# A change to a kernel

A Trainium2 kernel in Tile for eight cores. Each change is traced through the code before it is run; then its result is given, and at the end why.

## The inputs

From the reference program:

~~~python
kernel_name = 'mk_macaron_d1_jaxref_r8_867f2d'
_drawn_inputs = setup_float32
def setup_float32(seed: int=0):
    np.random.seed(seed)
    _w = jnp.asarray
    def _L0_attn_setup():
        import jax, jax.numpy as jnp
        import numpy as np
        B, L, D = (2, 256, 128)
        H, HD = (16, 64)
        LD = 32
        key = jax.random.key(0)
        ks = jax.random.split(key, 6)
        s = lambda fan_in: 1.0 / np.sqrt(fan_in)
        x_bld = jax.random.normal(ks[0], (B, L, D), dtype=jnp.float32)
        Wq = jax.random.normal(ks[1], (D, H, HD), dtype=jnp.float32) * s(D)
        Wkv_down = jax.random.normal(ks[2], (D, LD), dtype=jnp.float32) * s(D)
        Wk_up = jax.random.normal(ks[3], (LD, H, HD), dtype=jnp.float32) * s(LD)
        Wv_up = jax.random.normal(ks[4], (LD, H, HD), dtype=jnp.float32) * s(LD)
        Wout = jax.random.normal(ks[5], (H, HD, D), dtype=jnp.float32) * s(H * HD)
        return {'x_bld': x_bld, 'Wq': Wq, 'Wkv_down': Wkv_down, 'Wk_up': Wk_up, 'Wv_up': Wv_up, 'Wout': Wout}
    _L0_attn_in = _L0_attn_setup()
    def _L0_ffn_setup():
        import jax, jax.numpy as jnp
        import numpy as np
        INT4_QMAX = 7.0
        def simulate_quantize_int4(w):
            scale = jnp.max(jnp.abs(w)) / INT4_QMAX
            q = jnp.clip(jnp.round(w / scale), -8.0, 7.0)
            return q * scale
        key = jax.random.key(0)
        k_x, k_w, k_bias, k_a, k_b = jax.random.split(key, 5)
        d_in, features, rank = (128, 128, 16)
        x = jax.random.normal(k_x, (4, 1024, d_in), dtype=jnp.float32)
        kernel = jax.random.normal(k_w, (d_in, features), dtype=jnp.float32)
        bias = jax.random.normal(k_bias, (features,), dtype=jnp.float32)
        a = jax.random.normal(k_a, (d_in, rank), dtype=jnp.float32) * (1.0 / np.sqrt(d_in))
        b = jax.random.normal(k_b, (rank, features), dtype=jnp.float32) * 0.01
        return {'x': x, 'kernel': kernel, 'bias': bias, 'a': a, 'b': b}
    _L0_ffn_in = _L0_ffn_setup()
    _d = {'L0_attn_x_bld': _L0_attn_in['x_bld'], 'L0_attn_Wq': _L0_attn_in['Wq'], 'L0_attn_Wkv_down': _L0_attn_in['Wkv_down'], 'L0_attn_Wk_up': _L0_attn_in['Wk_up'], 'L0_attn_Wv_up': _L0_attn_in['Wv_up'], 'L0_attn_Wout': _L0_attn_in['Wout'], 'L0_ffn_kernel': _L0_ffn_in['kernel'], 'L0_ffn_bias': _L0_ffn_in['bias'], 'L0_ffn_a': _L0_ffn_in['a'], 'L0_ffn_b': _L0_ffn_in['b']}
    _x0 = _d['L0_attn_x_bld']
    _d['L0_attn_x_bld'] = jax.random.normal(jax.random.fold_in(jax.random.key(0), 1), (16, 512, 128), dtype=_x0.dtype)
    del _x0
    return _d
def setup_float32(seed=0):
    import zlib
    import numpy as np
    out = dict(_drawn_inputs(seed))
    spreads = {}
    factors = {'L0_ffn_a': 8.0, 'L0_ffn_b': 8.0}
    for name, (base, spread) in spreads.items():
        noise = np.random.default_rng([zlib.crc32(name.encode()), seed]).standard_normal(out[name].shape)
        drawn = base * np.exp(spread * noise) if base else spread * noise
        out[name] = jnp.asarray(drawn.astype(out[name].dtype))
    for name, factor in factors.items():
        out[name] = (out[name] * factor).astype(out[name].dtype)
    return out
def setup_inputs():
    return {k: jnp.asarray(v).astype(jnp.bfloat16) for k, v in setup_float32(0).items()}
~~~

## The kernel

This version passes the check below.

~~~python
import concourse.bass as bass
from concourse import mybir
from concourse.libnrt import PhysicalAddress, get_dma_mask_from_physical, logical_to_physical_core_id
BF = mybir.dt.bfloat16
F32 = mybir.dt.float32
ALU = mybir.AluOpType
ACTF = mybir.ActivationFunctionType
AX = mybir.AxisListType
NT = 8
MAGIC = 12582912.0
R7 = 0.14285714924335479736328125
def input_shard_spec():
    return {"L0_attn_x_bld": (("core_a", "core_b", "hbm"), None, None)}
def kernel(tc, ins, outs):
    nc = tc.nc
    out = outs[0]
    x = ins["L0_attn_x_bld"]
    Wq, Wkv = ins["L0_attn_Wq"], ins["L0_attn_Wkv_down"]
    Wk, Wv, Wo = ins["L0_attn_Wk_up"], ins["L0_attn_Wv_up"], ins["L0_attn_Wout"]
    kern, bias, la, lb = ins["L0_ffn_kernel"], ins["L0_ffn_bias"], ins["L0_ffn_a"], ins["L0_ffn_b"]
    V, S, G, PE = nc.vector, nc.scalar, nc.gpsimd, nc.tensor
    with tc.sbuf_pool(name="cst", bufs=1) as cst, \
         tc.sbuf_pool(name="wk", bufs=2) as wk, \
         tc.sbuf_pool(name="pp", bufs=6) as pp, \
         tc.psum_pool(name="ps", bufs=2) as ps, \
         tc.psum_pool(name="py", bufs=2) as py, \
         tc.psum_pool(name="pm", bufs=2) as pm:
        def m_tile(shape, dt, name):
            return pm.tile(shape, dt, name=name, tag="m")
        x_sb = cst.tile([128, NT, 128], BF, name="x_sb")
        xv = x.rearrange("b (t p) d -> p (b t) d", p=128)
        kern_sb = cst.tile([128, 128], BF, name="kern_sb")
        wq_sb = cst.tile([128, 8, 128], BF, name="wq_sb")
        wk_sb = cst.tile([32, 8, 128], BF, name="wk_sb")
        a_sb = cst.tile([128, 16], BF, name="a_sb")
        b_sb = cst.tile([16, 128], BF, name="b_sb")
        wkv_sb = cst.tile([128, 32], BF, name="wkv_sb")
        bias_bc = cst.tile([128, 128], BF, name="bias_bc")
        wv_sb = cst.tile([32, 8, 128], BF, name="wv_sb")
        wo_sb = cst.tile([128, 8, 128], BF, name="wo_sb")
        nc.sync.dma_start(out=kern_sb[:], in_=kern[:, :])
        S.dma_start(out=x_sb[:, 0:4, :], in_=xv[:, 0:4, :])
        nc.sync.dma_start(out=a_sb[:], in_=la[:, :])
        S.dma_start(out=wk_sb[:], in_=Wk.rearrange("c (p two) k -> c p (two k)", two=2))
        S.preload_act_table_set("natural_log_exp_and_others")
        nc.sync.dma_start(out=b_sb[:], in_=lb[:, :])
        nc.sync.dma_start(out=wq_sb[:], in_=Wq.rearrange("d (p two) k -> d p (two k)", two=2))
        nc.sync.dma_start(out=wkv_sb[:], in_=Wkv[:, :])
        nc.sync.dma_start(out=bias_bc[:], in_=bias.rearrange("(o f) -> o f", o=1).to_broadcast((128, 128)))
        nc.sync.dma_start(out=x_sb[:, 4:8, :], in_=xv[:, 4:8, :])
        nc.sync.dma_start(out=wv_sb[:], in_=Wv.rearrange("c (p two) k -> c p (two k)", two=2))
        nc.sync.dma_start(out=wo_sb[:], in_=Wo.rearrange("(p two) k o -> (two k) p o", two=2))
        ones = cst.tile([128, 128], BF, name="ones")
        ident = cst.tile([128, 128], BF, name="ident")
        cen = cst.tile([128, 128], BF, name="cen")
        wkT = cst.tile([128, 8, 2, 32], BF, name="wkT")
        wkvZ = cst.tile([128, 640], BF, name="wkvZ")
        eps = cst.tile([128, 1], F32, name="eps")
        mhalf = cst.tile([128, 4], F32, name="mhalf")
        v1 = cst.tile([128, NT, 33], BF, name="v1")
        wvT = cst.tile([128, 8, 128], BF, name="wvT")
        recv = cst.tile([128, 8, NT, 128], BF, name="recv")
        warm = cst.tile([128, 512], BF, name="warm")
        V.memset(warm[:], 0.0)
        V.memset(ones[:], 1.0)
        G.memset(cen[:], -1.0 / 128)
        G.affine_select(out=ident[:], in_=ones[:], pattern=[[-1, 128]], base=0, channel_multiplier=1,
                        compare_op=ALU.is_equal, fill=0.0)
        G.affine_select(out=cen[:], in_=cen[:], pattern=[[-1, 128]], base=0, channel_multiplier=1,
                        compare_op=ALU.not_equal, fill=127.0 / 128)
        V.memset(wkT[:], 0.0)
        V.memset(wkvZ[:], 0.0)
        V.memset(eps[:], 1e-5)
        V.memset(v1[:], 1.0)
        V.memset(mhalf[:], -0.5)
        G.memset(wvT[:], 0.0)
        G.memset(recv[:, :, 6:8, :], 0.0)
        x1 = cst.tile([128, NT, 128], BF, name="x1")
        xpb = cst.tile([128, NT, 128], F32, name="xpb")
        x1nT = cst.tile([128, NT, 128], BF, name="x1nT")
        xT = cst.tile([128, NT, 128], BF, name="xT")
        latZ = cst.tile([128, NT, 4, 128], BF, name="latZ")
        lat4 = cst.tile([128, 4, 128], BF, name="lat4")
        wkv4 = cst.tile([128, 4, 32], BF, name="wkv4")
        G.memset(latZ[:, 4:8, :, :], 0.0)
        qT = cst.tile([128, 2, 4, 512], BF, name="qT")
        r_all = cst.tile([128, NT, 16], F32, name="r_all")
        weff = cst.tile([128, 128], BF, name="weff")
        wc = cst.tile([128, 128], BF, name="wc")
        hb = cst.tile([128, 128], BF, name="hb")
        wqk = cst.tile([128, 4, 128], BF, name="wqk")
        wvo = cst.tile([128, 4, 128], BF, name="wvo")
        yn_all = cst.tile([128, NT, 4, 4, 32], BF, name="yn_all")
        osb = cst.tile([128, NT, 128], BF, name="osb")
        def small(n):
            return cst.tile([128, 1], F32, name=n)
        def warm_up(n, cols=512):
            for _ in range(n):
                pz = py.tile([128, 512], F32, name="pz", tag="y")
                PE.matmul(pz[:, 0:cols], warm[:, 0:128], warm[:, 0:cols], start=True, stop=True)
        def stats(src, n, mv):
            st = wk.tile([128, 4, 6], F32, name="st")
            for i in range(n):
                V.bn_stats(out=st[:, i, :], in_=src[:, i, :])
            for i in range(n):
                V.bn_aggr(out=mv[:, i, :], in_=st[:, i, :])
        def rstd(mv, n, on_act):
            ve = wk.tile([128, 4], F32, name="ve")
            rs = wk.tile([128, 4], F32, name="rs")
            if on_act:
                S.activation(ve[:, 0:n], mv[:, 0:n, 1], ACTF.Ln, bias=eps[:])
                S.activation(rs[:, 0:n], ve[:, 0:n], ACTF.Exp, scale=-0.5)
            else:
                G.tensor_scalar(out=ve[:, 0:n], in0=mv[:, 0:n, 1], scalar1=1e-5, scalar2=None, op0=ALU.add)
                G.tensor_tensor(out=rs[:, 0:n], in0=ve[:, 0:n], in1=mhalf[:, 0:n], op=ALU.pow)
            return rs
        def new_mv():
            return wk.tile([128, 4, 2], F32, name="mv")
        def norm(src, mv, rs, i, dst):
            V.tensor_scalar(out=dst, in0=src, scalar1=mv[:, i, 0:1], scalar2=rs[:, i:i + 1],
                            op0=ALU.subtract, op1=ALU.mult)
        def ffn_psum(t, w, xt):
            pf = m_tile([128, 128], F32, "pf")
            PE.matmul(pf[:], xt, w[:], start=True, stop=True)
            return pf
        def put_x1(t, pf, rs):
            V.scalar_tensor_tensor(out=x1[:, t, :], in0=pf[:], scalar=rs, in1=xpb[:, t, :], op0=ALU.mult, op1=ALU.add)
        def q_psum(t):
            pq = m_tile([128, 4, 128], F32, "pq")
            for g in range(4):
                PE.matmul(pq[:, g, :], wqk[:, g, :], x1nT[:, t, :], start=(g == 0), stop=(g == 3), skip_group_check=True)
            return pq
        def lat_psum(t):
            pl = m_tile([128, 4, 128], F32, "pl")
            for j in range(4):
                PE.matmul(pl[:, j, :], wkvZ[:, j * 128:j * 128 + 128], x1nT[:, t, :], start=(j == 0), stop=(j == 3),
                          skip_group_check=True)
            return pl
        def v_proj(t):
            pvv = m_tile([128, 32], F32, "pvv")
            PE.matmul(pvv[:], x1nT[:, t, :], wkv_sb[:], start=True, stop=True)
            V.tensor_copy(v1[:, t, 0:32], pvv[:])
        def q_cols(t):
            return qT[:, t // 4, :, (t % 4) * 128:(t % 4) * 128 + 128]
        def bias_add(t0, n):
            G.tensor_tensor(out=xpb[:, t0:t0 + n, :], in0=x_sb[:, t0:t0 + n, :],
                            in1=hb[:].unsqueeze(1).to_broadcast((128, n, 128)), op=ALU.add)
        def weights_vo():
            pv = m_tile([128, 8, 32], BF, "pv")
            for i in range(8):
                PE.transpose(pv[:, i, :], wv_sb[:, i, :], ident[0:32, 0:32])
            for par in range(2):
                for hh in range(2):
                    V.tensor_copy(
                        wvT[hh * 64:hh * 64 + 64, par::2, par * 64 + hh * 32:par * 64 + hh * 32 + 32],
                        pv[hh * 64:hh * 64 + 64, par::2, :])
            yield
            po = m_tile([128, 4, 128], F32, "po")
            for i in range(8):
                PE.matmul(po[:, i // 2, :], wvT[:, i, :], wo_sb[:, i, :], start=(i == 0), stop=(i == 7),
                          skip_group_check=True)
            V.tensor_copy(wvo[:], po[:])
            yield
        def front1(t0):
            ts = slice(t0, t0 + 2)
            c0 = (t0 - 4) * 128
            pf = m_tile([128, 2, 128], F32, "pf2")
            for i in range(2):
                PE.matmul(pf[:, i, :], xT[:, t0 + i, :], wc[:], start=(i == 0), stop=(i == 1), skip_group_check=True)
            for i in range(2):
                put_x1(t0 + i, pf[:, i, :], rs4[:, t0 - 4 + i:t0 - 3 + i])
            yield
            mv = new_mv()
            stats(x1[:, ts, :], 2, mv)
            rs = rstd(mv, 2, False)
            yield
            yield
            xn = wk.tile([128, 2, 128], BF, name="xn4")
            for i in range(2):
                norm(x1[:, t0 + i, :], mv, rs, i, xn[:, i, :])
            yield
            pt2 = m_tile([128, 2, 128], BF, "pt2")
            for i in range(2):
                PE.transpose(pt2[:, i, :], xn[:, i, :], ident[:])
            V.tensor_copy(x1nT[:, ts, :], pt2[:])
            yield
            xf = x1nT[:, ts, :].rearrange("p t c -> p (t c)")
            pl = m_tile([128, 2, 128], F32, "pl4")
            PE.matmul(pl[:], wkv4[:].rearrange("p r c -> p (r c)"), xf, start=True, stop=True)
            V.tensor_copy(lat4[:, t0 - 4:t0 - 2, :], pl[:])
            for j in range(4):
                nc.sync.dma_start(out=latZ[32 * j:32 * j + 32, ts, j, :], in_=lat4[32 * j:32 * j + 32, t0 - 4:t0 - 2, :])
            yield
            for g in range(0, 4, 2):
                pq = m_tile([128, 2, 256], F32, "pq4")
                for i in range(2):
                    PE.matmul(pq[:, i, :], wqk[:, g + i, :], xf, start=(i == 0), stop=(i == 1), skip_group_check=True)
                V.tensor_copy(qT[:, 1, g:g + 2, c0:c0 + 256], pq[:])
                yield
            pvv = m_tile([128, 2, 32], F32, "pvv4")
            for i in range(2):
                PE.matmul(pvv[:, i, :], x1nT[:, t0 + i, :], wkv_sb[:], start=(i == 0), stop=(i == 1), skip_group_check=True)
            V.tensor_copy(v1[:, ts, 0:32], pvv[:])
            yield
        def tail(t, yn, last):
            pt = m_tile([128, 4, 128], BF, "pty")
            for g in range(4):
                PE.transpose(pt[:, g, :], yn[:, g, :, :].rearrange("p a c -> p (a c)"), ident[:])
            ynT = wk.tile([128, 4, 128], BF, name="ynT")
            V.tensor_copy(ynT[:], pt[:])
            yield
            po = m_tile([128, 128], F32, "pox")
            for g in range(4):
                PE.matmul(po[:], ynT[:, g, :], wvo[:, g, :], start=(g == 0), stop=(g == 3))
            x2 = wk.tile([128, 1, 128], BF, name="x2")
            V.tensor_tensor(out=x2[:, 0, :], in0=po[:], in1=x1[:, t, :], op=ALU.add)
            mv = new_mv()
            stats(x2, 1, mv)
            rs = rstd(mv, 1, last)
            yield
            x2b = wk.tile([128, 128], F32, name="x2b")
            pt3 = m_tile([128, 128], BF, "pt3")
            PE.transpose(pt3[:], x2[:, 0, :], ident[:])
            xT3 = wk.tile([128, 128], BF, name="xT3")
            V.tensor_copy(xT3[:], pt3[:])
            (V if last else G).tensor_tensor(out=x2b[:], in0=x2[:, 0, :], in1=hb[:], op=ALU.add)
            yield
            pf = ffn_psum(t, wc, xT3[:])
            V.scalar_tensor_tensor(out=osb[:, t, :], in0=pf[:], scalar=rs[:, 0:1], in1=x2b[:], op0=ALU.mult, op1=ALU.add)
            yield
        chunks = []
        for t in range(NT):
            for jp in range(2):
                kbs = [t % 4] + list(range(t % 4))
                for i, kb in enumerate(kbs):
                    chunks.append((t // 4, t % 4, jp, kb, i == 0, i == len(kbs) - 1))
        state = {}
        def emit_S(c):
            b, qt, jp, kb, first, last = c
            s = ps.tile([128, 2, 4, 128], F32, name="s")
            for jj in range(2):
                PE.matmul(s[:, jj, :, :], latZ[:, b * 4 + kb, jp * 2 + jj, :],
                          qT[:, b, :, qt * 128:qt * 128 + 128], start=True, stop=True)
            p = pp.tile([128, 2, 4, 128], BF, name="p")
            S.activation(p[:], s[:], ACTF.Exp, scale=0.125)
            if kb == qt:
                G.affine_select(out=p[:], in_=p[:], pattern=[[0, 8], [1, 128]], base=0, channel_multiplier=-1,
                                compare_op=ALU.is_ge, fill=0.0)
            return p
        def emit_AV(c, p):
            b, qt, jp, kb, first, last = c
            t = b * 4 + qt
            if first:
                state["y", t, jp] = py.tile([128, 4, 2, 33], F32, name="y")
            y, yn = state["y", t, jp], yn_all[:, t, :, :, :]
            for g in range(4):
                for jj in range(2):
                    PE.matmul(y[:, g, jj, :], p[:, jj, g, :], v1[:, b * 4 + kb, :],
                              start=first and g == 0 and jj == 0, stop=last and g == 3 and jj == 1,
                              skip_group_check=True)
            if last:
                rr = r_all[:, t, jp * 8:jp * 8 + 8].rearrange("p (g j) -> p g j", g=4)
                V.reciprocal(rr, y[:, :, :, 32])
                V.tensor_tensor(out=yn[:, :, jp * 2:jp * 2 + 2, :], in0=y[:, :, :, 0:32],
                                in1=rr.unsqueeze(3).to_broadcast((128, 4, 2, 32)), op=ALU.mult)
                if jp == 1:
                    tails.append((t, tail(t, yn, t == NT - 1)))
        fronts, tails = [], []
        def step(q):
            while q:
                if next(q[0][1], 0) == 0:
                    t = q.pop(0)[0]
                    if q is tails:
                        finished(t)
                    continue
                return True
            return False
        ov = out.rearrange("(r b) (t p) d -> p r (b t) d", r=8, p=128)
        def broadcast(i, t0, n):
            inc = cc.remote_dma_broadcast_einops(recv[:, :, t0:t0 + n, :], osb[:, t0:t0 + n, :],
                                                 remote_sem=cc.sems[i], repeat="R p t c -> S p R t c")
            cc.wait_inc(cc.sems[i], inc, acquire=[recv[:, :, t0:t0 + n, :]])
            for t in range(t0, t0 + n):
                nc.sync.dma_start(out=ov[:, :, t, :], in_=recv[:, :, t, :])
        def finished(t):
            if t == 3:
                broadcast(0, 0, 4)
            if t == 5:
                broadcast(1, 4, 2)
        with tc.collective(replica_groups=[list(range(8))], shared_outs=[recv[:]], sems=4) as cc:
          with tc.manual_schedule(engines={mybir.EngineType.PE, mybir.EngineType.Activation, mybir.EngineType.DVE}):
            amax = cst.tile([128, 1], BF, name="amax")
            warm_up(4)
            warm_up(1, 256)
            V.tensor_reduce(out=amax[:], in_=kern_sb[:], axis=AX.X, op=ALU.max, apply_absolute_value=True)
            pa = m_tile([1, 128], BF, "pa")
            PE.transpose(pa[:], amax[:], ident[:])
            gmax = cst.tile([1, 1], BF, name="gmax")
            V.tensor_reduce(out=gmax[:], in_=pa[:], axis=AX.X, op=ALU.max)
            warm_up(1)
            pg = m_tile([128, 1], F32, "pg")
            PE.matmul(pg[:], ones[0:1, :], gmax[:], start=True, stop=True)
            pat = m_tile([16, 128], BF, "pat")
            PE.transpose(pat[:], a_sb[:], ident[:])
            aT = cst.tile([16, 128], BF, name="aT")
            S.mul(aT[:], pat[:], 0.5)
            pk = ps.tile([128, 8, 32], BF, name="pk", tag="s")
            for i in range(8):
                PE.transpose(pk[:, i, :], wk_sb[:, i, :], ident[0:32, 0:32])
            S.copy(wkT[0:64, :, 0, :], pk[0:64, :, :])
            S.copy(wkT[64:128, :, 1, :], pk[64:128, :, :])
            ptx = m_tile([128, 3, 128], BF, "ptx3")
            for i in range(1, 4):
                PE.transpose(ptx[:, i - 1, :], x_sb[:, i, :], ident[:])
            warm_up(2, 256)
            rg, gm, s0, e0, e1, scale = small("rg"), small("gm"), small("s0"), small("e0"), small("e1"), small("scale")
            rinv, d0, d1, nd, hs = small("rinv"), small("d0"), small("d1"), small("nd"), small("hs")
            q0 = cst.tile([128, 128], F32, name="q0")
            q1 = cst.tile([128, 128], F32, name="q1")
            V.tensor_copy(gm[:], pg[:])
            V.reciprocal(rg[:], pg[:])
            V.tensor_scalar(out=s0[:], in0=gm[:], scalar1=R7, scalar2=None, op0=ALU.mult)
            V.tensor_scalar(out=rinv[:], in0=rg[:], scalar1=7.0, scalar2=None, op0=ALU.mult)
            V.scalar_tensor_tensor(out=e0[:], in0=s0[:], scalar=-8.0, in1=gm[:], op0=ALU.mult, op1=ALU.add)
            V.tensor_scalar(out=q0[:], in0=kern_sb[:], scalar1=rinv[:], scalar2=384.0, op0=ALU.mult, op1=ALU.add)
            V.tensor_tensor(out=e1[:], in0=e0[:], in1=s0[:], op=ALU.add)
            mv0 = new_mv()
            stats(x_sb[:, 0:1, :], 1, mv0)
            rs0 = rstd(mv0, 1, True)
            S.mul(hb[:], bias_bc[:], 0.5)
            xn0 = cst.tile([128, 128], BF, name="xn0")
            G.tensor_scalar(out=xn0[:], in0=x_sb[:, 0, :], scalar1=mv0[:, 0, 0:1], scalar2=rs0[:, 0:1],
                            op0=ALU.subtract, op1=ALU.mult)
            bias_add(0, 1)
            bias_add(1, 3)
            S.copy(xT[:, 1:4, :], ptx[:])
            wqT = cst.tile([128, 8, 128], BF, name="wqT")
            for half in range(2):
                pt = ps.tile([128, 4, 128], BF, name="ptq", tag="s")
                for i in range(4):
                    PE.transpose(pt[:, i, :], wq_sb[:, half * 4 + i, :], ident[:])
                S.copy(wqT[:, half * 4:half * 4 + 4, :], pt[:])
            V.scalar_tensor_tensor(out=scale[:], in0=e1[:], scalar=R7, in1=s0[:], op0=ALU.mult, op1=ALU.add)
            V.tensor_scalar(out=q0[:], in0=q0[:], scalar1=-384.0, scalar2=None, op0=ALU.add)
            V.scalar_tensor_tensor(out=d0[:], in0=scale[:], scalar=-8.0, in1=gm[:], op0=ALU.mult, op1=ALU.add)
            V.tensor_scalar(out=hs[:], in0=scale[:], scalar1=0.5, scalar2=None, op0=ALU.mult)
            V.tensor_tensor(out=d1[:], in0=d0[:], in1=scale[:], op=ALU.add)
            V.tensor_tensor(out=nd[:], in0=d1[:], in1=rg[:], op=ALU.mult)
            V.scalar_tensor_tensor(out=q1[:], in0=q0[:], scalar=nd[:], in1=q0[:], op0=ALU.mult, op1=ALU.add)
            warm_up(1, 256)
            pt0 = m_tile([128, 128], BF, "pt0")
            PE.transpose(pt0[:], xn0[:], ident[:])
            S.copy(xT[:, 0, :], pt0[:])
            pab = m_tile([128, 128], F32, "pab")
            PE.matmul(pab[:], aT[:], b_sb[:], start=True, stop=True)
            V.tensor_scalar(out=q1[:], in0=q1[:], scalar1=MAGIC, scalar2=-MAGIC, op0=ALU.add, op1=ALU.add)
            V.tensor_scalar(out=q1[:], in0=q1[:], scalar1=-8.0, scalar2=7.0, op0=ALU.max, op1=ALU.min)
            pw = ps.tile([128, 8, 64], F32, name="pw", tag="s")
            for i in range(8):
                PE.matmul(pw[:, i, :], wqT[:, i, :], wkT[:, i, :, :], start=(i == 0), stop=(i == 7), skip_group_check=True)
            S.copy(wqk[:], pw[:].rearrange("p (g i) c -> p g (i c)", g=4))
            V.scalar_tensor_tensor(out=weff[:], in0=q1[:], scalar=hs[:], in1=pab[:], op0=ALU.mult, op1=ALU.add)
            warm_up(2, 128)
            pf0 = ffn_psum(0, weff, xT[:, 0, :])
            pc = m_tile([128, 128], F32, "pc")
            PE.matmul(pc[:], cen[:], weff[:], start=True, stop=True)
            warm_up(3, 256)
            S.copy(wc[:], pc[:])
            mv1 = new_mv()
            st1 = wk.tile([128, 4, 6], F32, name="st")
            V.bn_stats(out=st1[:, 0, :], in_=x_sb[:, 1, :])
            V.bn_stats(out=st1[:, 1, :], in_=x_sb[:, 2, :])
            V.tensor_tensor(out=x1[:, 0, :], in0=pf0[:], in1=xpb[:, 0, :], op=ALU.add)
            V.bn_stats(out=st1[:, 2, :], in_=x_sb[:, 3, :])
            mva = new_mv()
            st2 = wk.tile([128, 4, 6], F32, name="st")
            V.bn_stats(out=st2[:, 0, :], in_=x1[:, 0, :])
            V.bn_aggr(out=mv1[:, 0, :], in_=st1[:, 0, :])
            V.bn_aggr(out=mva[:, 0, :], in_=st2[:, 0, :])
            V.bn_aggr(out=mv1[:, 1, :], in_=st1[:, 1, :])
            V.bn_aggr(out=mv1[:, 2, :], in_=st1[:, 2, :])
            mv4 = cst.tile([128, 4, 2], F32, name="mv4")
            st4 = cst.tile([128, 4, 6], F32, name="st4")
            rsa = rstd(mva, 1, True)
            rs1 = rstd(mv1, 3, True)
            pf = py.tile([128, 3, 128], F32, name="pf123", tag="y")
            for i in range(3):
                PE.matmul(pf[:, i, :], xT[:, 1 + i, :], wc[:], start=(i == 0), stop=(i == 2), skip_group_check=True)
            ptx4 = ps.tile([128, 4, 128], BF, name="ptx4", tag="s")
            for i in range(4):
                PE.transpose(ptx4[:, i, :], x_sb[:, 4 + i, :], ident[:])
            warm_up(3, 256)
            V.tensor_copy(wkvZ[:].rearrange("p (r z) -> p r z", z=160)[:, :, 0:32],
                          wkv_sb[:].unsqueeze(1).to_broadcast((128, 4, 32)))
            xn2 = cst.tile([128, 4, 128], BF, name="xn2")
            norm(x1[:, 0, :], mva, rsa, 0, xn2[:, 0, :])
            put_x1(1, pf[:, 0, :], rs1[:, 0:1])
            mvb = new_mv()
            stats(x1[:, 1:2, :], 1, mvb)
            pt2 = m_tile([128, 128], BF, "pt2")
            PE.transpose(pt2[:], xn2[:, 0, :], ident[:])
            warm_up(2, 256)
            S.copy(x1nT[:, 0, :], pt2[:])
            put_x1(2, pf[:, 1, :], rs1[:, 1:2])
            pqs = [m_tile([128, 2, 128], F32, "pqs") for _ in range(2)]
            for g in range(4):
                PE.matmul(pqs[g // 2][:, g % 2, :], wqk[:, g, :], x1nT[:, 0, :],
                          start=(g % 2 == 0), stop=(g % 2 == 1), skip_group_check=True)
            pls = [ps.tile([128, 2, 128], F32, name="pls", tag="s") for _ in range(2)]
            for j in range(4):
                PE.matmul(pls[j // 2][:, j % 2, :], wkvZ[:, j * 128:j * 128 + 128], x1nT[:, 0, :],
                          start=(j % 2 == 0), stop=(j % 2 == 1), skip_group_check=True)
            warm_up(3, 256)
            S.copy(q_cols(0)[:, 0:2, :], pqs[0][:])
            V.tensor_copy(q_cols(0)[:, 2:4, :], pqs[1][:])
            S.copy(latZ[:, 0, 0:2, :], pls[0][:])
            V.tensor_copy(latZ[:, 0, 2:4, :], pls[1][:])
            rsb = rstd(mvb, 1, True)
            norm(x1[:, 1, :], mvb, rsb, 0, xn2[:, 1, :])
            p_0 = emit_S(chunks[0])
            pt2 = py.tile([128, 128], BF, name="pt2b", tag="y")
            PE.transpose(pt2[:], xn2[:, 1, :], ident[:])
            V.tensor_copy(x1nT[:, 1, :], pt2[:])
            put_x1(3, pf[:, 2, :], rs1[:, 2:3])
            mvc = new_mv()
            stats(x1[:, 2:4, :], 2, mvc)
            rsc = rstd(mvc, 2, False)
            pq = m_tile([128, 4, 128], F32, "pq")
            for g in range(4):
                PE.matmul(pq[:, g, :], wqk[:, g, :], x1nT[:, 1, :], start=(g == 0), stop=(g == 3), skip_group_check=True)
            V.tensor_copy(q_cols(1), pq[:])
            pls = [py.tile([128, 2, 128], F32, name="plb", tag="y") for _ in range(2)]
            for j in range(4):
                PE.matmul(pls[j // 2][:, j % 2, :], wkvZ[:, j * 128:j * 128 + 128], x1nT[:, 1, :],
                          start=(j % 2 == 0), stop=(j % 2 == 1), skip_group_check=True)
            for k in range(2):
                V.tensor_copy(latZ[:, 1, 2 * k:2 * k + 2, :], pls[k][:])
            p_1 = emit_S(chunks[1])
            v_proj(0)
            v_proj(1)
            V.tensor_copy(xT[:, 4:8, :], ptx4[:])
            V.tensor_copy(wkv4[:], wkv_sb[:].unsqueeze(1).to_broadcast((128, 4, 32)))
            ve4 = cst.tile([128, 4], F32, name="ve4")
            rs4 = cst.tile([128, 4], F32, name="rs4")
            def raw1():
                for h in range(2):
                    for i in range(2 * h, 2 * h + 2):
                        V.bn_stats(out=st4[:, i, :], in_=x_sb[:, 4 + i, :])
                    yield
                for i in range(4):
                    V.bn_aggr(out=mv4[:, i, :], in_=st4[:, i, :])
                G.tensor_scalar(out=ve4[:], in0=mv4[:, :, 1], scalar1=1e-5, scalar2=None, op0=ALU.add)
                G.tensor_tensor(out=rs4[:], in0=ve4[:], in1=mhalf[:], op=ALU.pow)
                yield
            def front0(t):
                norm(x1[:, t, :], mvc, rsc, t - 2, xn2[:, t, :])
                if t == 2:
                    yield
                pt2 = m_tile([128, 128], BF, "pt2")
                PE.transpose(pt2[:], xn2[:, t, :], ident[:])
                V.tensor_copy(x1nT[:, t, :], pt2[:])
                yield
                V.tensor_copy(q_cols(t), q_psum(t)[:])
                yield
                V.tensor_copy(latZ[:, t, :, :], lat_psum(t)[:])
                v_proj(t)
                yield
            bias_add(4, 4)
            fronts += [(2, front0(2)), (-1, raw1()), (3, front0(3)), (-1, weights_vo()), (5, front1(4)), (7, front1(6))]
            def need(t):
                while any(tt == t or tt == t + 1 and t % 2 == 0 and t >= 4 for tt, _ in fronts):
                    step(fronts)
            pend = [(chunks[0], p_0), (chunks[1], p_1)]
            LAG = 3
            for i, c in enumerate(chunks):
                if i < 2:
                    continue
                need(c[0] * 4 + c[1])
                p = emit_S(c)
                pend.append((c, p))
                step(fronts)
                if 8 <= i < 18 and i % 2 == 0:
                    step(fronts)
                if i >= 18:
                    step(tails)
                if i >= 20 and len(tails) > 1:
                    step(tails)
                if len(pend) > LAG:
                    emit_AV(*pend.pop(0))
            while pend:
                emit_AV(*pend.pop(0))
                step(tails)
            while tails:
                step(tails)
          for arm in tc.SwitchCoreId([mybir.EngineType.Pool], n=128):
                rank = arm.logical % 8
                root = logical_to_physical_core_id(arm.logical - rank, trn_type="TRN2")
                me = arm.pa.phys
                for i, t in enumerate((6, 7)):
                    if rank:
                        pa = PhysicalAddress.from_phys(root)
                        cc.remote_dma(recv[:, rank, t, :], osb[:, t, :], remote_sem=cc.sems[2 + i], pid=pa.pnc,
                                      routing_id=pa.rid, dma_engine_mask=get_dma_mask_from_physical(me, root))
                    else:
                        total = sum(bin(get_dma_mask_from_physical(
                            logical_to_physical_core_id(arm.logical + r, trn_type="TRN2"), me)).count("1")
                            for r in range(1, 8))
                        cc.wait_inc(cc.sems[2 + i], total, acquire=[recv[:, 1:8, t, :]])
          for t in (6, 7):
                nc.sync.dma_start(out=ov[:, 0, t, :], in_=osb[:, t, :])
          for t in (6, 7):
                nc.sync.dma_start(out=ov[:, 1:8, t, :], in_=recv[:, 1:8, t, :])
~~~

## The check

Each version is built for the chip and then run in the instruction-level simulator with its race detector on. The run must end, and the outputs must be finite and agree with the reference within bounds. A version can fail by a data race, a semaphore race, a deadlock, NaN or inf, wrong values, a read of memory that it has not written, or a refusal by the build. The simulator fills memory that was never written with NaN and refuses most reads of bytes that still belong to an earlier tile. Tile gives a tile its slot at its first write; tiles of one tag take their slots in the order in which the code first writes them, while other ready work may be reordered; a deadlock over slots is found when the kernel is built.

## Change 1, to the kernel above

~~~diff
--- before.py
+++ after.py
@@ -146,6 +146,7 @@
             G.tensor_tensor(out=xpb[:, t0:t0 + n, :], in0=x_sb[:, t0:t0 + n, :],
                             in1=hb[:].unsqueeze(1).to_broadcast((128, n, 128)), op=ALU.add)
         def weights_vo():
+            yield 1, 0.55
             pv = m_tile([128, 8, 32], BF, "pv")
             for i in range(8):
                 PE.transpose(pv[:, i, :], wv_sb[:, i, :], ident[0:32, 0:32])
@@ -154,14 +155,14 @@
                     V.tensor_copy(
                         wvT[hh * 64:hh * 64 + 64, par::2, par * 64 + hh * 32:par * 64 + hh * 32 + 32],
                         pv[hh * 64:hh * 64 + 64, par::2, :])
-            yield
+            yield 2, 0.6
             po = m_tile([128, 4, 128], F32, "po")
             for i in range(8):
                 PE.matmul(po[:, i // 2, :], wvT[:, i, :], wo_sb[:, i, :], start=(i == 0), stop=(i == 7),
                           skip_group_check=True)
             V.tensor_copy(wvo[:], po[:])
-            yield
         def front1(t0):
+            yield 1, 0.55
             ts = slice(t0, t0 + 2)
             c0 = (t0 - 4) * 128
             pf = m_tile([128, 2, 128], F32, "pf2")
@@ -169,46 +170,45 @@
                 PE.matmul(pf[:, i, :], xT[:, t0 + i, :], wc[:], start=(i == 0), stop=(i == 1), skip_group_check=True)
             for i in range(2):
                 put_x1(t0 + i, pf[:, i, :], rs4[:, t0 - 4 + i:t0 - 3 + i])
-            yield
+            yield 1, 0.6
             mv = new_mv()
             stats(x1[:, ts, :], 2, mv)
             rs = rstd(mv, 2, False)
-            yield
-            yield
+            yield 3, 0.45
             xn = wk.tile([128, 2, 128], BF, name="xn4")
             for i in range(2):
                 norm(x1[:, t0 + i, :], mv, rs, i, xn[:, i, :])
-            yield
+            yield 2, 0.2
             pt2 = m_tile([128, 2, 128], BF, "pt2")
             for i in range(2):
                 PE.transpose(pt2[:, i, :], xn[:, i, :], ident[:])
             V.tensor_copy(x1nT[:, ts, :], pt2[:])
-            yield
+            yield 1, 0.33
             xf = x1nT[:, ts, :].rearrange("p t c -> p (t c)")
             pl = m_tile([128, 2, 128], F32, "pl4")
             PE.matmul(pl[:], wkv4[:].rearrange("p r c -> p (r c)"), xf, start=True, stop=True)
             V.tensor_copy(lat4[:, t0 - 4:t0 - 2, :], pl[:])
             for j in range(4):
                 nc.sync.dma_start(out=latZ[32 * j:32 * j + 32, ts, j, :], in_=lat4[32 * j:32 * j + 32, t0 - 4:t0 - 2, :])
-            yield
             for g in range(0, 4, 2):
+                yield 1, 0.6
                 pq = m_tile([128, 2, 256], F32, "pq4")
                 for i in range(2):
                     PE.matmul(pq[:, i, :], wqk[:, g + i, :], xf, start=(i == 0), stop=(i == 1), skip_group_check=True)
                 V.tensor_copy(qT[:, 1, g:g + 2, c0:c0 + 256], pq[:])
-                yield
+            yield 1, 0.13
             pvv = m_tile([128, 2, 32], F32, "pvv4")
             for i in range(2):
                 PE.matmul(pvv[:, i, :], x1nT[:, t0 + i, :], wkv_sb[:], start=(i == 0), stop=(i == 1), skip_group_check=True)
             V.tensor_copy(v1[:, ts, 0:32], pvv[:])
-            yield
         def tail(t, yn, last):
+            yield 2, 0.33
             pt = m_tile([128, 4, 128], BF, "pty")
             for g in range(4):
                 PE.transpose(pt[:, g, :], yn[:, g, :, :].rearrange("p a c -> p (a c)"), ident[:])
             ynT = wk.tile([128, 4, 128], BF, name="ynT")
             V.tensor_copy(ynT[:], pt[:])
-            yield
+            yield 2, 0.5
             po = m_tile([128, 128], F32, "pox")
             for g in range(4):
                 PE.matmul(po[:], ynT[:, g, :], wvo[:, g, :], start=(g == 0), stop=(g == 3))
@@ -217,17 +217,20 @@
             mv = new_mv()
             stats(x2, 1, mv)
             rs = rstd(mv, 1, last)
-            yield
             x2b = wk.tile([128, 128], F32, name="x2b")
+            if not last:
+                G.tensor_tensor(out=x2b[:], in0=x2[:, 0, :], in1=hb[:], op=ALU.add)
+            yield 1, 0.13
             pt3 = m_tile([128, 128], BF, "pt3")
             PE.transpose(pt3[:], x2[:, 0, :], ident[:])
             xT3 = wk.tile([128, 128], BF, name="xT3")
             V.tensor_copy(xT3[:], pt3[:])
-            (V if last else G).tensor_tensor(out=x2b[:], in0=x2[:, 0, :], in1=hb[:], op=ALU.add)
-            yield
+            if last:
+                V.tensor_tensor(out=x2b[:], in0=x2[:, 0, :], in1=hb[:], op=ALU.add)
+            yield 2, 0.27
             pf = ffn_psum(t, wc, xT3[:])
             V.scalar_tensor_tensor(out=osb[:, t, :], in0=pf[:], scalar=rs[:, 0:1], in1=x2b[:], op0=ALU.mult, op1=ALU.add)
-            yield
+            finished(t)
         chunks = []
         for t in range(NT):
             for jp in range(2):
@@ -264,17 +267,31 @@
                 V.tensor_tensor(out=yn[:, :, jp * 2:jp * 2 + 2, :], in0=y[:, :, :, 0:32],
                                 in1=rr.unsqueeze(3).to_broadcast((128, 4, 2, 32)), op=ALU.mult)
                 if jp == 1:
-                    tails.append((t, tail(t, yn, t == NT - 1)))
-        fronts, tails = [], []
-        def step(q):
-            while q:
-                if next(q[0][1], 0) == 0:
-                    t = q.pop(0)[0]
-                    if q is tails:
-                        finished(t)
-                    continue
-                return True
-            return False
+                    tasks.append(Task(tail(t, yn, t == NT - 1), None, lambda: wvo_task.done))
+        tasks = []
+        clock = [0]
+        class Task:
+            def __init__(self, gen, tile, after=None):
+                self.gen, self.tile, self.after, self.done = gen, tile, after, False
+                gap, self.cost = next(gen)
+                self.ready = clock[0] + gap - 1
+            def run(self):
+                nxt = next(self.gen, None)
+                if nxt is None:
+                    self.done = True
+                    tasks.remove(self)
+                else:
+                    self.ready, self.cost = clock[0] + nxt[0], nxt[1]
+        def run_tasks(budget):
+            for t in list(tasks):
+                if t.ready <= clock[0] and t.cost <= budget + 0.05 and (t.after is None or t.after()):
+                    budget -= t.cost
+                    t.run()
+        def need(t):
+            for k in list(tasks):
+                if k.tile is not None and k.tile <= t:
+                    while not k.done:
+                        k.run()
         ov = out.rearrange("(r b) (t p) d -> p r (b t) d", r=8, p=128)
         def broadcast(i, t0, n):
             inc = cc.remote_dma_broadcast_einops(recv[:, :, t0:t0 + n, :], osb[:, t0:t0 + n, :],
@@ -444,54 +461,58 @@
             rs4 = cst.tile([128, 4], F32, name="rs4")
             def raw1():
                 for h in range(2):
+                    yield 1, 0.4
                     for i in range(2 * h, 2 * h + 2):
                         V.bn_stats(out=st4[:, i, :], in_=x_sb[:, 4 + i, :])
-                    yield
+                yield 1, 0.3
                 for i in range(4):
                     V.bn_aggr(out=mv4[:, i, :], in_=st4[:, i, :])
                 G.tensor_scalar(out=ve4[:], in0=mv4[:, :, 1], scalar1=1e-5, scalar2=None, op0=ALU.add)
                 G.tensor_tensor(out=rs4[:], in0=ve4[:], in1=mhalf[:], op=ALU.pow)
-                yield
+                yield 3, 0.0
             def front0(t):
+                yield 1, 0.22
                 norm(x1[:, t, :], mvc, rsc, t - 2, xn2[:, t, :])
-                if t == 2:
-                    yield
+                yield 1, 0.13
                 pt2 = m_tile([128, 128], BF, "pt2")
                 PE.transpose(pt2[:], xn2[:, t, :], ident[:])
                 V.tensor_copy(x1nT[:, t, :], pt2[:])
-                yield
+                yield 1, 0.6
                 V.tensor_copy(q_cols(t), q_psum(t)[:])
-                yield
+                yield 1, 0.6
                 V.tensor_copy(latZ[:, t, :, :], lat_psum(t)[:])
+                yield 1, 0.1
                 v_proj(t)
-                yield
             bias_add(4, 4)
-            fronts += [(2, front0(2)), (-1, raw1()), (3, front0(3)), (-1, weights_vo()), (5, front1(4)), (7, front1(6))]
-            def need(t):
-                while any(tt == t or tt == t + 1 and t % 2 == 0 and t >= 4 for tt, _ in fronts):
-                    step(fronts)
+            clock[0] = 2
+            raw_task = Task(raw1(), None)
+            f3 = Task(front0(3), 3)
+            f4 = Task(front1(4), 4, lambda: raw_task.done)
+            f6 = Task(front1(6), 6, lambda: f4.cost <= 0.33 or f4.done)
+            wvo_task = Task(weights_vo(), None, lambda: f4.done)
+            tasks[:0] = [Task(front0(2), 2), raw_task, f3, f4, wvo_task, f6]
             pend = [(chunks[0], p_0), (chunks[1], p_1)]
             LAG = 3
             for i, c in enumerate(chunks):
                 if i < 2:
                     continue
+                clock[0] = i
                 need(c[0] * 4 + c[1])
                 p = emit_S(c)
                 pend.append((c, p))
-                step(fronts)
-                if 8 <= i < 18 and i % 2 == 0:
-                    step(fronts)
-                if i >= 18:
-                    step(tails)
-                if i >= 20 and len(tails) > 1:
-                    step(tails)
+                budget = 0.85
                 if len(pend) > LAG:
+                    if pend[0][0][5]:
+                        budget -= 0.45
                     emit_AV(*pend.pop(0))
+                run_tasks(budget)
             while pend:
+                clock[0] += 1
                 emit_AV(*pend.pop(0))
-                step(tails)
-            while tails:
-                step(tails)
+                run_tasks(1.0)
+            while tasks:
+                clock[0] += 1
+                run_tasks(1.0)
           for arm in tc.SwitchCoreId([mybir.EngineType.Pool], n=128):
                 rank = arm.logical % 8
                 root = logical_to_physical_core_id(arm.logical - rank, trn_type="TRN2")
~~~

### Trace

1. The diff, in order.
- `weights_vo`, `front1`, `tail`, `raw1`, `front0`: each bare `yield` becomes `yield gap, cost`, with a first yield before any work. Tags touched: `m` (PSUM, 2 bufs) and the `wk` tags `mv`, `st`, `ve`, `rs`, `xn4`, `ynT`, `x2`, `x2b`, `xT3` (2 bufs each).
- `tail`: the Pool add into `x2b` moves ahead of the transposes, and `finished(t)` moves inside.
- `step`, `fronts` and `tails` become `Task`, `run_tasks(budget)` and `need`. Several tails may now be open together.
- Tails wait on `wvo_task.done`, `f4` on `raw_task.done`, `wvo_task` on `f4.done`, `f6` on `f4`.
- Main loop: budget 0.85, less 0.45 when the AV chunk is a last one.

2. The chunk table. Tile t has 2·(t%4+1) chunks: t0 0–1, t1 2–5, t2 6–11, t3 12–19, t4 20–21, t5 22–25, t6 26–31, t7 32–39. Last flags fall on 0, 1, 3, 5, 8, 11, 15, 19, 20, 21, 23, 25, 28, 31, 35, 39. At i=3 `pend` reaches 4, so trip i emits AV(i−3). The tail of t appears with its jp=1 last chunk: tail0 at i=4, tail1 at 8, tail2 at 14, tail3 at 22, tail4 at 24.

3. First trips, testing whether `need` can force a stage before its input exists.
- i=2: front0(2) 0.22, raw 0.4, f3 0.22.
- i=3 (0.4): front0(2) 0.13, f3 0.13.
- i=4 (0.4): raw's second half.
- i=5: front0(2) 0.6, then raw's 0.3 against 0.25+0.05; if rounding refuses it, it runs at i=6.
- i=6: `need(2)` finishes front0(2).
- i=7: f3's q stage. i=8 (0.4): raw is done, or at i=9 in the other case.
- i=9: f3's latent stage. i=10: f3 done, and f4's first stage 0.55.

So `rs4` is written in program order before `put_x1` reads it, and f3 is done before `need(3)` at i=12. The read-before-write suspicion closes for `rs4`.

4. Middle trips.
- i=12: f4 stats (0.6). i=15: f4 norm (0.45).
- i=16: f6's first stage, since `f4.cost` is 0.2.
- i=17: f4's transposes 0.2, f6's stats 0.6 against 0.65+0.05.
- i=18: f4's latents. i=19: f4's first q pair.
- i=20: `need(4)` finishes f4; then `wvo_task` runs its first stage (0.55), next ready at 22 with cost 0.6.
- i=21: f6's norm.
- i=22, 23, 24: AV(19), AV(20), AV(21) are all last, so the budget is 0.4 and 0.6 never fits. f6 runs 0.2 at 23 and 0.33 at 24.
- i=25: AV(22), budget 0.85: `wvo_task` completes, leaving 0.25. tail0's 0.33 does not fit in 0.30.

At this point tails 0, 1, 2, 3 and 4 are all waiting at their first stage.

5. Can a later tail overtake and make `broadcast(0, 0, 4)` read an unwritten `osb` row? Tails sit in list order and have equal costs. A refused earlier tail leaves the same or a smaller budget for a later one at the same stage, and its ready time is never later. `finished(3)` therefore comes after tails 0–2. Closed.

6. The release of the queue.
- i=26: `need(6)` finishes f6. AV(23) is last, budget 0.4. tail0 runs its 0.33 stage: `pty0` transposes, copy into `ynT0`; next at 28, cost 0.5.
- i=27: AV(24), budget 0.85. tail0 is not ready. tail1 runs 0.33 (`pty1`, `ynT1`), leaving 0.52. tail2 runs 0.33 (`pty2`, `ynT2`), leaving 0.19.
- i=28: AV(25) is last, budget 0.4. tail0's 0.5 exceeds 0.45; tail1 is not ready until 29, and tail2 likewise. tail3, ready since 23, fits 0.33: `pty3`, `ynT3`.
- i=29: AV(26), budget 0.85. tail0 runs `po = m_tile([128, 128], F32, "pox")`.

7. Slots of `ynT`: `wk` has bufs=2. `ynT0` and `ynT1` fill both. `ynT2` is first written at i=27 by `V.tensor_copy(ynT[:], pt[:])`. A slot frees only after the readers of `ynT0`, namely `PE.matmul(po[:], ynT[:, g, :], wvo[:, g, :], ...)` of tail0, at i=29. Is that alone fatal? Not by itself: PE could run ahead to that matmul while DVE holds the copy, provided nothing on the way needs DVE.

8. What lies on PE between the two.
- emit_S(28) and emit_S(29) need `s` slots freed by the exponential on ACT, which does not wait on the held copy.
- AV(25) goes on into the already open `y` of t5, jp=1. AV(26) opens a new `y`; the slot of t5, jp=0 was freed by the normalisation at i=26, ahead of the held copy. PE passes both.
- The `m` tag has two slots. `pty1` is freed by the `ynT1` copy, so `pty3` takes that slot. `pty2` holds the other until the held `ynT2` copy reads it. `pty3` is released only by the `ynT3` copy, which stands behind the `ynT2` copy on DVE.
- `pox` of tail0 is the next `m` tile and finds both slots taken.

9. The cycle: the `ynT2` copy waits for tail0's matmuls; these need an `m` slot; both slots wait for the `ynT2` and `ynT3` copies. Could another order break it? PE, DVE and ACT are under `tc.manual_schedule`, so their code order stands, and first writes within tag `m` follow code order too. So the later copy cannot slip past the held one on VectorE. The cycle stays.

10. The remaining places. `mv` and `rs` of f4 and f6 do not overlap each other, because f6's stats at 17 follow f4's norm at 15. The moved `x2b` add reads an `x2` already written just above, and its SBUF operands suit Pool. Neither place offers an earlier fault.

11. Weighing: step 9 rests on fixed Python arithmetic with margins above rounding (0.33 against 0.52, 0.5 against 0.45), so it holds on every schedule. The expected outcome is a slot deadlock over `ynT` and `m`, found when the kernel is built, before any value is computed.

Verdict before the run: it deadlocks (chance of passing: 3 in 100).

### Result

The version deadlocked.

~~~text
concourse.bass_interp.DeadlockException: Deadlock detected!
Tile ynT_992 (needed by I-993, InstTensorCopy from kernel.py::210) is waiting for a slot of tag 'ynT' (without tag= or offset=, a tile's tag is its name) of pool 'wk' (bufs=2); all of that tag's slots are held by ynT_964, ynT_985.
Tile pox_1031 (needed by I-1032, InstMatmult from kernel.py::214) is waiting for a slot of tag 'm' of pool 'pm' (bufs=2); all of that tag's slots are held by pty_1009, pty_987.
If the tiles on a line above must be live at the same time, raise bufs= for their tag or give some of them another tag.
Core 0, ins I-1007, InstReciprocal from kernel.py::266 deadlocked waiting for instruction I-993, InstTensorCopy from kernel.py::210 to start in instruction I-1007
Core 0, ins I-1008, InstTensorTensor from kernel.py::267 deadlocked waiting for instruction I-1007, InstReciprocal from kernel.py::266 to complete in instruction I-1008
Core 0, ins I-1015, InstTensorCopy from kernel.py::210 deadlocked waiting for instruction I-993, InstTensorCopy from kernel.py::210 to start in instruction I-1015
Core 0, ins I-1015, InstTensorCopy from kernel.py::210 deadlocked waiting for instruction I-1008, InstTensorTensor from kernel.py::267 to start in instruction I-1015
Core 0, ins I-1033, InstMatmult from kernel.py::214 deadlocked waiting for instruction I-1032, InstMatmult from kernel.py::214 to start in instruction I-1033
Core 0, ins I-1034, InstMatmult from kernel.py::214 deadlocked waiting for instruction I-1033, InstMatmult from kernel.py::214 to start in instruction I-1034
Core 0, ins I-1037, InstTensorTensor from kernel.py::216 deadlocked waiting for instruction I-1035, InstMatmult from kernel.py::214 to complete in instruction I-1037
Core 0, ins I-1037, InstTensorTensor from kernel.py::216 deadlocked waiting for instruction I-1015, InstTensorCopy from kernel.py::210 to start in instruction I-1037
Core 0, ins I-1040, InstBNStats from kernel.py::104 deadlocked waiting for instruct
~~~

## Trying a fix

Steps 7 to 9 found this. ynT_964 and ynT_985 are tails 0 and 1, waiting ynT_992 is tail 2; pty_987 and pty_1009 belong to tails 2 and 3, pox_1031 to tail 0. A tail must wait for the one two before it; that covers every two-slot `wk` tag.

~~~diff
--- before.py
+++ after.py
@@ -268,6 +268,8 @@
                                 in1=rr.unsqueeze(3).to_broadcast((128, 4, 2, 32)), op=ALU.mult)
                 if jp == 1:
-                    tasks.append(Task(tail(t, yn, t == NT - 1), None, lambda: wvo_task.done))
-        tasks = []
+                    tails.append(Task(tail(t, yn, t == NT - 1), None,
+                                      lambda: wvo_task.done and (t < 2 or tails[t - 2].done)))
+                    tasks.append(tails[t])
+        tasks, tails = [], []
         clock = [0]
         class Task:
~~~

At most two tails are open, so each reader of a `ynT`, `x2`, `x2b`, `xT3` or `rs` slot precedes its next writer in code. The fronts are finished by then. Each `m` tile is released inside its own stage, so no copy waits on later work. List order still finishes tails 0 to 2 before `broadcast(0, 0, 4)`, and `while tasks` drains the rest. The remaining risk is a hidden fault in the later drain, which the deadlock masked; it looks small. Chance of passing: 91 in 100.

The patched version passed the check.

The run confirms that holding each tail for `tails[t - 2].done` ends the deadlock and that no fault hid behind it; the patched version was not run on a chip. The patch cures the fault and keeps the costed tasks and two tails open together. It gives up the overlap of a third tail. "A tail must wait" is too strong: more slots for `ynT` are another place to mend, not run.

## Why change 1 failed

On engines that keep code order, a slot's next writer may wait only for readers that can run without anything queued behind that writer. The rule comes from the order that `tc.manual_schedule` keeps on PE and DVE and from the deadlock message. Before the change, `step` advanced only `q[0]`, so one tail was under way at a time and its reads preceded the next tail's writes.

On a chip. The build stops while the instructions are being ordered, so no program exists and nothing reaches a chip.

The trace in hindsight. The forecast was right, and by the real cause. Step 6 decided it, and its order of stages holds. Step 4's count of five waiting tails holds as well: tail4 is created at i=24 by AV(21), and `next(gen)` leaves it at its first stage.

The result agrees with step 8 in that the tile PE lacks is `pox`, not one of the chunks between. The patched version bears out steps 7 to 9: with at most two tails open the cycle is gone, and the slot counts are unchanged. It does not show whether a third `ynT` slot alone would have been enough.

To carry over. When a scheduler that ran one generator at a time starts to interleave several, count by hand how many are open at each stage, and compare that with the `bufs` of every tag that a stage writes and a later stage reads. With code order kept on the engines, check whether the reader that frees a slot itself needs a slot held behind the blocked write.
